# A change to a kernel

A Trainium2 kernel in Tile. Each change is traced through the code before it is run; then its result is given, and at the end why.

## The inputs

The reference program's inputs, by name, type and shape:

~~~text
L0_attn_u: float32 [2, 1024, 1024]
L0_attn_Lambda_ri: float32 [64, 2]
L0_attn_p_ri: float32 [64, 2]
L0_attn_q_ri: float32 [64, 2]
L0_attn_Vc_ri: float32 [64, 64, 2]
L0_attn_Ct_ri: float32 [1, 64, 2]
L0_attn_Bp: float32 [64, 1]
L0_attn_D: float32 [1]
L0_attn_log_step: float32 [1]
L0_ffn_gate_qweight: int32 [128, 2752]
L0_ffn_gate_scales: float32 [8, 2752]
L0_ffn_gate_qzeros: int32 [8, 344]
L0_ffn_gate_g_idx: int32 [1024]
L0_ffn_up_qweight: int32 [128, 2752]
L0_ffn_up_scales: float32 [8, 2752]
L0_ffn_up_qzeros: int32 [8, 344]
L0_ffn_up_g_idx: int32 [1024]
L0_ffn_down_qweight: int32 [344, 1024]
L0_ffn_down_scales: float32 [21, 1024]
L0_ffn_down_qzeros: int32 [21, 128]
L0_ffn_down_g_idx: int32 [2752]
~~~

## The kernel

This version passes the check below. Parts that the changes do not touch are left out, as marked.

~~~python
import math
from contextlib import ExitStack
import concourse.bass as bass
import concourse.tile as tile
from concourse import mybir
from concourse.masks import make_identity
from concourse._compat import with_exitstack
F32 = mybir.dt.float32
BF16 = mybir.dt.bfloat16
F16 = mybir.dt.float16
I32 = mybir.dt.int32
I8 = mybir.dt.int8
U8 = mybir.dt.uint8
U16 = mybir.dt.uint16
F32R = mybir.dt.float32r
AF = mybir.ActivationFunctionType
ALU = mybir.AluOpType
AX = mybir.AxisListType
ET = mybir.EngineType
PSUM = bass.MemoryType.PSUM
DRAM = bass.MemoryType.DRAM
P = 128
HID = 1024
INTER = 2752
TOK = 2048
TB = 512
NT = TB // P
NC = HID // P
NF = (INTER + P - 1) // P
GK = 8
GD = 21
TW = 6
WIDE = INTER // P
HALF = INTER - WIDE * P
WAVES = [list(range(3 * w, 3 * w + 3)) for w in range(5)] + [[15, 16], [17, 18], [19, 20]]
STEPS = [(w, g) for w in range(len(WAVES)) for g in range(GK)]
NH = HID // 512
EIGHT = 8.0
LIFT = 2.0**20
NST = 64
EPS = 1e-5
# ... lines 42 to 44 left out
ROUND = 12582912.0
def width(f):
    return min(P, INTER - f * P)
# ... lines 48 to 79 left out
):
# ... lines 81 to 83 left out
    const = ctx.enter_context(tc.tile_pool(name="const", bufs=1))
    small = ctx.enter_context(tc.tile_pool(name="small", bufs=2))
    xpool = ctx.enter_context(tc.tile_pool(name="x", bufs=10))
    xtpool = ctx.enter_context(tc.tile_pool(name="xT", bufs=1))
    hpool = ctx.enter_context(tc.tile_pool(name="h", bufs=2 * NF))
    wpool = ctx.enter_context(tc.tile_pool(name="w", bufs=5))
    bpool = ctx.enter_context(tc.tile_pool(name="bytes", bufs=6))
    qpool = ctx.enter_context(tc.tile_pool(name="q", bufs=4))
    gpool = ctx.enter_context(tc.tile_pool(name="g", bufs=3))
    hfpool = ctx.enter_context(tc.tile_pool(name="hf", bufs=3))
    ypool = ctx.enter_context(tc.tile_pool(name="y", bufs=4))
    ppool = ctx.enter_context(tc.tile_pool(name="ps", bufs=1, space=PSUM))
    dpool = ctx.enter_context(tc.tile_pool(name="dram", bufs=1, space=DRAM))
    turn_of = list(range(8))
    held = {}
    def bank(name, hold=False):
        i = next(i for i in turn_of if i not in held.values())
        turn_of.remove(i)
        turn_of.append(i)
        tile_ = ppool.tile([P, 512], F32, tag=f"bank{i}", name=name)
        if hold:
            held[id(tile_)] = i
        return tile_
    def acc(name):
        return bank(name, hold=True)
    def give_back(*tiles):
        for tile_ in tiles:
            i = held.pop(id(tile_))
            turn_of.remove(i)
            turn_of.append(i)
    def t4(name):
        return xpool.tile([P, HID], F32, tag="x", name=name)
    def t2(name, dt=F32):
        return hpool.tile([P, 512], dt, tag="h", name=name)
    ident = const.tile([P, P], F32, tag="ident", name="ident")
    make_identity(nc, ident)
    row_t = const.tile([P, 1], F32, tag="row", name="row_t")
    shift_t = const.tile([P, 1], I32, tag="shift", name="shift_t")
    def in_order_of_writing(f, *engines):
        start = len(nc.cur_bb.bb.instructions)
        got = f()
        written = list(nc.cur_bb.bb.instructions)
        for e in engines:
            last = next((i for i in reversed(written[:start]) if i.engine == e), None)
            for ins in written[start:]:
                if ins.engine == e:
                    if last is not None:
                        tc.add_manual_dep(
                            ins,
                            last.name,
                            mybir.DependencyInfo(
                                mybir.DependencyClass.NoSync, mybir.DependencyReason.DATA
                            ),
                            reason="order of writing",
                        )
                    last = ins
        return got
    x = {}
    ln = {}
    def load_x(b, src):
        x[b] = []
        for t in range(NT):
            xt = t4(f"x_{b}_{t}")
            nc.sync.dma_start(xt, src[t])
            x[b].append(xt)
    def rows_of(dram, b):
        return [dram[bass.ds(b * TB + t * P, P), :] for t in range(NT)]
    def moments(b, k):
        for _ in moments_by_tile(b, k):
            pass
    def moments_by_tile(b, k):
        name = f"{b}_{k}"
        stats = small.tile([P, NT, 2, 6], F32, tag="stats", name=f"stats_{name}")
        mv = small.tile([P, NT, 2], F32, tag="mv", name=f"mv_{name}")
        for t in range(NT):
            for i in range(2):
                nc.vector.bn_stats(stats[:, t, i, :], x[b][t][:, bass.ts(i, 512)])
            nc.vector.bn_aggr(mv[:, t, :], stats[:, t, :, :].rearrange("p a s -> p (a s)"))
            yield
        guess(b, k, mv)
    def guess(b, k, mv):
        name = f"{b}_{k}"
        ve = small.tile([P, NT], F32, tag="ve", name=f"ve_{name}")
        nc.vector.tensor_scalar(ve, mv[:, :, 1], EPS, None, ALU.add)
        r = small.tile([P, NT], F32, tag="r", name=f"r_{name}")
        half = small.tile([P, NT], I32, tag="half", name=f"half_{name}")
        nc.vector.tensor_scalar(half, ve.bitcast(I32), 1, None, ALU.logical_shift_right)
        nc.vector.tensor_scalar(
            r.bitcast(I32), half, -1.0, float(0x5F3759DF), ALU.mult, ALU.add
        )
        ln[b] = (mv, ve, r)
    def deviations(b, k, factor=1.0):
        mv, ve, r = ln.pop(b)
        e = small.tile([P, NT], F32, tag="e", name=f"e_{b}_{k}")
        for three in (3.0, 12.0, 768.0):
            nc.vector.tensor_tensor(e, r, r, ALU.mult)
            nc.vector.tensor_tensor(e, e, ve, ALU.mult)
            nc.vector.scalar_tensor_tensor(r, e, three, r, ALU.subtract, ALU.mult)
        nc.vector.tensor_scalar(r, r, -factor / 8192, None, ALU.mult)
        for t in range(NT):
            ln[b, t] = (mv[:, t, 0:1], r[:, t : t + 1], k)
        return r
    def normalized(b, t):
        m, r, k = ln[b, t]
        n = t4(f"xn_{b}_{k}_{t}")
        nc.vector.tensor_scalar(n, x[b][t], m, r, ALU.subtract, ALU.mult)
        return n
    def turned(n, name):
        ps = bank(name)
        for k in range(4):
            nc.tensor.transpose(ps[:, bass.ts(k, P)], n[:, bass.ts(k, P)], ident)
        return ps.rearrange("p (c t) -> p c t", c=4)
    pieces = {}
    def turn(b, t, n, half, by_pool=False):
        k = ln[b, t][2]
        if b not in pieces:
            pieces[b] = [
                xtpool.tile([P, NC, TB], dt, tag=f"xT{w}", name=f"xT{w}_{b}_{k}")
                for w, dt in (("h", F32R), ("l", F16))
            ]
        hi, lo = (a[:, 4 * half : 4 * half + 4, bass.ts(t, P)] for a in pieces[b])
        ps = turned(n, f"pt_{b}_{k}_{t}_{half}")
        if by_pool:
            both = gpool.tile([P, TB], F32, tag="g", name=f"turn_{b}_{k}_{t}_{half}")
            both = both.rearrange("p (c t) -> p c t", c=4)
            nc.scalar.copy(both, ps)
            nc.gpsimd.tensor_copy(hi, both)
            nc.gpsimd.tensor_tensor(lo, both, hi.bitcast(F32), ALU.subtract)
        else:
            nc.scalar.copy(hi, ps)
            nc.vector.tensor_tensor(lo, ps, hi.bitcast(F32), ALU.subtract)
    UNITS = 2 * WIDE + 1
    rat = const.tile([P, UNITS, GK], F32, tag="rat", name="rat")
    ratd = const.tile([P, NC, GD], F32, tag="ratd", name="ratd")
    s_gu = const.tile([P, UNITS, GK], F32, tag="s_gu", name="s_gu")
    s_dn = const.tile([P, NC, GD], F32, tag="s_dn", name="s_dn")
    z_dram = dpool.tile([2 * GK, INTER], I32, tag="z", name="z_dram")
    zd_dram = dpool.tile([GD, HID], I32, tag="zd", name="zd_dram")
    ok = const.tile([P, 8], F32, tag="ok", name="ok")
    flag = const.tile([1, 1], I32, tag="flag", name="flag")
    SEG = 8
    SEGD = 4
    def zero_words(which):
        if which:
            n = HID // 8 // SEGD
            z = t2("zq_1").bitcast(I32)[: GD * SEGD, :n]
            nc.sync.dma_start(z, down_qz.rearrange("g (s n) -> (g s) n", s=SEGD))
            return z
        n = INTER // 8 // SEG
        z = t2("zq_0").bitcast(I32)[:, :n]
        for i, src in enumerate((gate_qz, up_qz)):
            own = slice(GK * SEG * i, GK * SEG * (i + 1))
            nc.scalar.dma_start(z[own], src.rearrange("g (s n) -> (g s) n", s=SEG))
        return z
# ... lines 238 to 256 left out
    def zero_points(which, z):
        p, n = z.shape
        zi, tab = (t2(f"{a}_{which}").bitcast(I32)[:p, : 8 * n] for a in ("zi", "ztab"))
        unpacked_zeros(tab, z, zi)
        dst, seg = (zd_dram, SEGD) if which else (z_dram, SEG)
        nc.sync.dma_start(dst.rearrange("g (s n) -> (g s) n", s=seg), tab)
    def inverse(inv, s, name):
        sq = t2(f"sq_{name}")[:, : s.shape[1]]
        nc.vector.tensor_tensor(sq, s, s, ALU.mult)
        nc.vector.scalar_tensor_tensor(inv, sq, 2.0**-60, s, ALU.is_lt, ALU.add)
        nc.vector.reciprocal(inv, inv)
    def scale_rows(k0, k1, queue=nc.sync):
        n = k1 - k0
        row = t4(f"srow_{k0}") if n > 4 else t2(f"srow_{k0}")
        for m, src in enumerate((gate_s, up_s)):
            queue.dma_start(row[m * GK : (m + 1) * GK, : n * P], src[:, k0 * P : k1 * P])
        if k1 < WIDE:
            return row, None
        half = t2("srow_half")
        for m, src in enumerate((gate_s, up_s)):
            queue.dma_start(half[:GK, m * HALF : (m + 1) * HALF], src[:, WIDE * P :])
        return row, half
# ... lines 279 to 281 left out
        ps = bank(f"ps_s{k0}")
# ... lines 283 to 302 left out
        ps = bank("ps_d")
# ... lines 304 to 322 left out
    def in_range(s, col):
        n = s.shape[1]
        sq = t2(f"rs_{col}")[:, :n]
        nc.vector.tensor_tensor(sq, s, s, ALU.mult)
        for k, (op, lim) in enumerate(((ALU.is_ge, 2.0**-60), (ALU.is_le, 2.0**60))):
            t = t2(f"rg_{col}_{k}")[:, :n]
            nc.vector.tensor_scalar(t, sq, lim, None, op)
            nc.vector.tensor_reduce(ok[:, col + k : col + k + 1], t, AX.X, ALU.min)
    def in_order():
# ... lines 332 to 335 left out
        for dst, src, o in ((row_t, c_row, HID - 2), (shift_t.bitcast(F32), c_shift.bitcast(F32), HID - 1)):
            nc.sync.dma_start(ix[:, o : o + 1], src)
            nc.gpsimd.tensor_copy(dst, ix[:, o : o + 1])
        raw = ix.bitcast(I32)[:32, : 3 * P].rearrange("p (i k) -> p i k", i=3)
        nc.gpsimd.memset(raw, GD - 1)
        for i, src in enumerate((gate_idx, up_idx)):
            nc.sync.dma_start(raw[:GK, i, :], src.rearrange("(g k) -> g k", k=P))
        full = INTER // P
        nc.sync.dma_start(raw[:full, 2, :], down_idx[: full * P].rearrange("(g k) -> g k", k=P))
        nc.sync.dma_start(raw[full : full + 1, 2, : INTER - full * P], down_idx[full * P :].unsqueeze(0))
        f = t4("ixf")[:32, : 3 * P].rearrange("p (i k) -> p i k", i=3)
        nc.vector.tensor_copy(f, raw)
        nc.vector.tensor_scalar(f, f, float(GD - 1), None, ALU.min)
        want = small.tile([32, 1], F32, tag="want", name="want")
        nc.vector.tensor_scalar(want, row_t[:32], float(GD - 1), None, ALU.min)
        nc.vector.tensor_scalar(f, f, want, None, ALU.is_equal)
        nc.vector.tensor_reduce(
            ok[:GK, 4:5], f[:GK, 0:2].rearrange("p i k -> p (i k)"), AX.X, ALU.min
        )
        nc.vector.tensor_reduce(ok[: full + 1, 5:6], f[: full + 1, 2], AX.X, ALU.min)
        all_ok = small.tile([P, 1], F32, tag="all_ok", name="all_ok")
        nc.vector.tensor_reduce(all_ok, ok[:, 0:6], AX.X, ALU.min)
        ps = bank("ps_ok")
        nc.tensor.matmul(ps[:1, :1], all_ok, ok[:, 6:7], start=True, stop=True)
        nc.vector.tensor_scalar(flag, ps[:1, :1], P - 0.5, None, ALU.is_lt)
    def units(w):
        got = [2 * f + i for i in range(2) for f in WAVES[w]]
        return got + [2 * WIDE] * (w == len(WAVES) - 1)
    width_of = lambda w: len(units(w)) * P
    w_q = [
        dpool.tile([HID, width_of(w)], I8, tag=f"wq{w}", name=f"wq{w}") for w in range(len(WAVES))
    ]
    wd_q = [dpool.tile([INTER, 512], I8, tag=f"wdq{a}", name=f"wdq{a}") for a in range(NH)]
    def columns(w):
        f0, f1 = WAVES[w][0], WAVES[w][-1] + 1
        got = [(i, f0 * P, f1 * P) for i in range(2)]
        if w == len(WAVES) - 1:
            got += [(i, WIDE * P, INTER) for i in range(2)]
        o = 0
        for i, lo, hi in got:
            yield slice(o, o + hi - lo), i, lo, hi
            o += hi - lo
    first_tile = bpool.tile([P, width_of(0)], I8, tag="b", name="b_0_0")
    minus_128 = const.tile([P, 1], F32, tag="minus_128", name="minus_128")
    packed = {}
    NIBBLES = 0x78787878
    def fetch(w, queues=(nc.sync, nc.sync)):
        raw = t4(f"raw_{w}").bitcast(I32)[:, : width_of(w)]
        for own, i, lo, hi in columns(w):
            queues[i].dma_start(raw[:, own], (gate_qw, up_qw)[i][:, lo:hi])
        packed[w] = [raw, None]
    def fetch_zeros(w):
        z = t4(f"z_{w}").bitcast(I32)[:, : width_of(w)]
        for own, i, lo, hi in columns(w):
            src = z_dram[GK * i : GK * i + GK, lo:hi]
            nc.sync.dma_start(z[:, own], src.unsqueeze(1).to_broadcast([GK, 16, hi - lo]))
        packed[w][1] = z
    def first_zero_words():
        n = width_of(0) // 8
        z = t2("zq_first").bitcast(I32)[:, :n]
        for queue, (own, i, lo, hi) in zip((nc.sync, nc.scalar), columns(0)):
            own = slice(own.start // 8, own.stop // 8)
            src = (gate_qz, up_qz)[i][:, lo // 8 : hi // 8]
            wide = src.unsqueeze(1).to_broadcast([GK, 16, own.stop - own.start])
            queue.dma_start(z[:, own], wide)
        return z
    def first_split(zq):
        n = width_of(0)
        z, zi, even = (t4(f"{a}_w0").bitcast(I32)[:, :n] for a in ("z", "zi", "even"))
        raw = packed.pop(0)[0]
        unpacked_zeros(z, zq, zi)
        nc.vector.tensor_scalar(even, raw, 3, NIBBLES, ALU.logical_shift_left, ALU.bitwise_and)
        nc.vector.tensor_scalar(raw, raw, 1, NIBBLES, ALU.logical_shift_right, ALU.bitwise_and)
        for part in (even, raw):
            both = part.bitcast(U16)
            nc.vector.tensor_tensor(both, both, z.bitcast(U16), ALU.add)
        nc.vector.tensor_scalar(both, both, 0x8080, None, ALU.bitwise_xor)
        def rest():
            upper = even.bitcast(U16).rearrange("p (n k) -> p n k", k=2)[:, :, 1]
            nc.vector.tensor_scalar(upper, upper, 0x8080, None, ALU.bitwise_xor)
        def dequantize(j):
            q = qpool.tile([P, n], I8, tag="q", name=f"q_0_{j}")
            view = lambda a, dt: a.bitcast(dt).rearrange("p (n k) -> p k n", k=4)[:, j // 2, :]
            if j in (0, 2):
                nc.scalar.activation(q, view(even, U8), AF.Identity, bias=minus_128)
            else:
                nc.gpsimd.tensor_copy(q, view(raw if j % 2 else even, I8))
            nc.sync.dma_start(first_tile[j:P:8], q[: P // 8])
            nc.gpsimd.dma_start(w_q[0].rearrange("(r j) n -> j r n", j=8)[j], q)
        return rest, dequantize
    def signed_bytes(key, raw, even, z):
        nc.vector.tensor_scalar(even, raw, 3, NIBBLES, ALU.logical_shift_left, ALU.bitwise_and)
        yield
        nc.vector.tensor_scalar(raw, raw, 1, NIBBLES, ALU.logical_shift_right, ALU.bitwise_and)
        yield
        for part in (even, raw):
            both = part.bitcast(U16)
            nc.vector.tensor_tensor(both, both, z.bitcast(U16), ALU.add)
            yield
            nc.vector.tensor_scalar(both, both, 0x8080, None, ALU.bitwise_xor)
            yield
        view = lambda a: a.bitcast(I8).rearrange("p (n k) -> p k n", k=4)
        packed[key] = view(even), view(raw)
    def split(w):
        raw, z = packed[w]
        even = t4(f"even_{w}").bitcast(I32)[:, : width_of(w)]
        return signed_bytes(w, raw, even, z)
    def in_pieces(at, hooks_and_steps, pieces):
        held = {}
        def piece(last):
            def step():
                if not held:
                    held[0] = pieces()
                for _ in held[0]:
                    if not last:
                        break
            in_order_of_writing(step, ET.DVE)
        for i, (hooks, s) in enumerate(hooks_and_steps):
            last = i == len(hooks_and_steps) - 1
            at(hooks, s, lambda last=last: piece(last))
    def dequantize(w, j):
        q = qpool.tile([P, width_of(w)], I8, tag="q", name=f"q_{w}_{j}")
        nc.gpsimd.tensor_copy(q, packed[w][j % 2][:, j // 2, :])
        nc.sync.dma_start(w_q[w].rearrange("(r j) n -> j r n", j=8)[j], q)
        if j == 7:
            packed.pop(w)
    def fetch_down(a, rt):
        n = min(P, INTER // 8 - rt * P)
        cs = bass.ts(a, 512)
        both = t4(f"rawd_{a}_{rt}").bitcast(I32)[:n].rearrange("p (i n) -> p i n", i=2)
        nc.sync.dma_start(both[:, 0], down_qw[rt * P : rt * P + n, cs])
        z = t4(f"zd_{a}_{rt}").bitcast(I32)[:n, :512]
        g0 = 8 * rt
        full = min(8, GD - g0)
        src = zd_dram[g0 : g0 + full, cs]
        nc.sync.dma_start(z[: 16 * full], src.unsqueeze(1).to_broadcast([full, 16, 512]))
        if n > 16 * full:
            rest = n - 16 * full
            nc.sync.dma_start(z[16 * full :], zd_dram[GD - 1 : GD, cs].to_broadcast([rest, 512]))
        packed[a, rt] = (both, z)
    def split_down(a, rt):
        both, z = packed[a, rt]
        return signed_bytes((a, rt), both[:, 0], both[:, 1], z)
    def dequantize_down(a, rt, j):
        src = packed[a, rt][j % 2][:, j // 2, :]
        n = src.shape[0]
        q = qpool.tile([P, 512], I8, tag="q", name=f"qd_{a}_{rt}_{j}")[:n]
        nc.gpsimd.tensor_copy(q, src)
        rows = wd_q[a][8 * P * rt : 8 * P * rt + 8 * n]
        nc.sync.dma_start(rows.rearrange("(r j) n -> j r n", j=8)[j], q)
        if j == 7:
            packed.pop((a, rt))
    def first_weights(up, dn, at):
        for w in range(1, len(WAVES)):
            s0 = 8 * w - 12 if w != 2 else 7
            if w > 1:
                in_pieces(at, [(up, s0 - 1)], lambda w=w: split(w))
            else:
                both = lambda: [None for _ in split(1)]
                at(up, 0, lambda both=both: in_order_of_writing(both, *STARTING))
            if 1 < w < len(WAVES) - 1:
                both = lambda w=w: (fetch(w + 1), fetch_zeros(w + 1))
                at(up, s0, lambda both=both: in_order_of_writing(both, ET.SP))
            for j in range(8):
                s = s0 + j if w > 2 else j // 2 + s0 * (w - 1)
                at(up, s, lambda w=w, j=j: dequantize(w, j))
        s0 = len(STEPS) - 12
        when = lambda n: (up, s0 + n) if n < 12 else (dn, (5 * (n - 12)) // 6)
        for n in range(6 * 8):
            k, j = divmod(n, 8)
            a, rt = divmod(k, 3)
            if j == 0:
                at(*when(max(0, n - 7)), lambda a=a, rt=rt: fetch_down(a, rt))
                steps = [when(max(0, n - d)) for d in (4, 3, 3, 2, 1, 0)]
                in_pieces(at, steps, lambda a=a, rt=rt: split_down(a, rt))
            at(*when(n), lambda a=a, rt=rt, j=j: dequantize_down(a, rt, j))
    LOAD, MAKE = 4, 3
    queue = []
    for j in range(TOK // TB * 2):
        queue += [(j, "up", s) for s in range(len(STEPS))]
        queue += [(j, "down", d) for d in range(NH * NF)]
    loaded, made = {}, {}
    def load_bytes(i):
        j, stage, s = queue[i]
        if i == 0:
            loaded[i] = first_tile
            return
        if stage == "up":
            w, g = STEPS[s]
            loaded[i] = t = bpool.tile([P, width_of(w)], I8, tag="b", name=f"b_{j}_{s}")
            nc.sync.dma_start(t, w_q[w][bass.ts(g, P), :])
            return
        a, f = divmod(s, NF)
        loaded[i] = t = bpool.tile([P, 512], I8, tag="b", name=f"bd_{j}_{s}")
        m = width(f)
        for o in range(0, P, m):
            nc.sync.dma_start(t[o : o + m], wd_q[a][f * P : f * P + m, :])
    def make_weights(i):
        j, stage, s = queue[i]
        b = loaded.pop(i)
        made[i] = t = wpool.tile(list(b.shape), F32R, tag="w", name=f"w_{stage}_{j}_{s}")
        if j == 0 and stage == "up" and s > 2 and s % GK in (1, 2, 5):
            nc.scalar.copy(t, b)
        else:
            nc.gpsimd.tensor_copy(t, b)
    at_use = [0]
    def next_weights():
        i = at_use[0]
        at_use[0] += 1
        for k in range(LOAD) if i == 0 else ():
            load_bytes(k)
        for k in range(MAKE) if i == 0 else ():
            make_weights(k)
        if i + LOAD < len(queue):
            load_bytes(i + LOAD)
        if i + MAKE < len(queue):
            make_weights(i + MAKE)
        return made.pop(i)
    h = {}
    def scaled(on_act, dst, src, sc):
        if on_act:
            nc.scalar.activation(dst, src, AF.Copy, scale=sc)
        else:
            nc.vector.tensor_tensor(dst, src, sc.to_broadcast([P, TB]), ALU.mult)
    def gate_up(j, b, hooks):
        hi, lo = pieces[b]
        ps = {}
        for s, (wi, g) in enumerate(STEPS):
            w = next_weights()
            for hook in hooks.get(s, ()):
                hook()
            fs = WAVES[wi]
            n = len(fs)
            order = [(2 * f + i, i * n + u) for u, f in enumerate(fs) for i in range(2)]
            if wi == len(WAVES) - 1:
                order.append((2 * WIDE, 2 * n))
            early = len(order) // 2
            turns = [(k, pos, k == 1) for k in range(2) for pos in range(early)]
            turns += [(k, pos, k == 0) for k in (1, 0) for pos in range(early, len(order))]
            for k, pos, done in turns:
                unit, col = order[pos]
                if g == 0 and unit not in ps:
                    ps[unit] = acc(f"pg_{j}_{unit}")
                p = ps[unit]
                weights = w[:, bass.ts(col, P)]
                if k == 0:
                    weights = weights.bitcast(BF16).rearrange("p (n k) -> p k n", k=2)[:, 1, :]
                nc.tensor.matmul(
                    p,
                    weights,
                    (lo, hi)[k][:, g, :],
                    start=(g == 0 and not done),
                    stop=(g == GK - 1 and done),
# ... lines 589 to 606 left out
    def gated(j, f, pg, pu):
        g = gpool.tile([P, TB], F32, tag="g", name=f"g_{j}_{f}")
        nc.scalar.activation(g, pg, AF.Silu, scale=rat[:, 2 * f, GK - 1 :])
        hf = hfpool.tile([P, TB], F32, tag="hf", name=f"hf_{j}_{f}")
        last = rat[:, 2 * f + 1, GK - 1 :]
        nc.vector.scalar_tensor_tensor(hf, pu, last, g, ALU.mult, ALU.mult)
        hi = hpool.tile([P, TB], F32R, tag="h", name=f"hh_{j}_{f}")
        nc.gpsimd.tensor_copy(hi, hf)
        lo = hpool.tile([P, TB], F32R, tag="h", name=f"hl_{j}_{f}")
        nc.gpsimd.tensor_tensor(lo, hf, hi.bitcast(F32), ALU.subtract)
        h[f] = (hi, lo)
    def gated_half(j, p):
        last = rat[:, 2 * WIDE, GK - 1 :]
        low, high = slice(0, HALF), slice(HALF, P)
        g = gpool.tile([P, TB], F32, tag="g", name=f"g_{j}_half")
        nc.scalar.activation(g[high], p[low], AF.Silu, scale=last[low])
        hf = hfpool.tile([P, TB], F32, tag="hf", name=f"hf_{j}_half")
        nc.vector.scalar_tensor_tensor(hf[high], p[high], last[high], g[high], ALU.mult, ALU.mult)
        both = hpool.tile([P, TB], F32R, tag="h", name=f"hb_{j}")
        nc.vector.tensor_copy(both[high], hf[high])
        nc.vector.tensor_tensor(both[low], hf[high], both[high].bitcast(F32), ALU.subtract)
        h[WIDE] = (both,)
    yT = {}
    def down(j, b, hooks):
        steps = [(a, f) for a in range(NH) for f in range(NF)]
        for d, (a, f) in enumerate(steps):
# ... lines 633 to 637 left out
            for c in range(4):
                for k, part in enumerate(reversed(h[f])):
                    nc.tensor.matmul(
                        ps[c],
# ... lines 642 to 650 left out
                elif f == NF - 1:
                    y = ypool.tile([P, TB], F32, tag="y", name=f"y_{j}_{a}_{c}")
# ... lines 653 to 656 left out
    def back(b, a, t):
        ps = bank(f"pb_{b}_{a}_{t}")
        for c in range(4):
            nc.tensor.transpose(ps[:, bass.ts(c, P)], yT[a, c][:, bass.ts(t, P)], ident)
        part = x[b][t][:, bass.ts(a, 512)]
        nc.vector.tensor_tensor(part, part, ps, ALU.add)
    near = const.tile([P, 4, P], F32, tag="near", name="near")
    after = const.tile([P, 4, P], F32, tag="after", name="after")
    ahead = const.tile([P, 4, P], F32, tag="ahead", name="ahead")
    middle = const.tile([P, 2, P], F32, tag="middle", name="middle")
    k_dram = dpool.tile([1, P - 1 + HID], F32, tag="k", name="k_dram")
    s4 = {}
    def s4_poles():
# ... lines 670 to 672 left out
        def tiny(n=1, dt=F32):
            used[0] += n
            return free[:, used[0] - n : used[0]].bitcast(dt)
        vec = tiny(8).rearrange("p (v c) -> p v c", c=2)
        vcr = vc[:, 0:2, :].rearrange("p c m -> p (c m)")[:, : 2 * NST]
        for o in (0, NST):
            for i, src in enumerate((lam_ri, p_ri, q_ri, ct_ri[0])):
                nc.sync.dma_start(vec[o : o + NST, i, :], src)
            nc.sync.dma_start(vcr[o : o + NST, :], vc_ri.rearrange("n m c -> n (m c)"))
# ... lines 682 to 755 left out
        v = tiny(8).rearrange("p (k c) -> p k c", c=2)
        for j, val in enumerate((bv, vec[:, 1, :])):
            swap = tiny(2)
            nc.vector.tensor_copy(swap[:, 0:1], val[:, 1:2])
            nc.vector.tensor_scalar(swap[:, 1:2], val[:, 0:1], -1.0, None, ALU.mult)
            yield
            for i, src in enumerate((3, 2)):
                o = v[:, 2 * i + j, :]
                nc.vector.tensor_scalar(o, val, vec[:, src, 0:1], None, ALU.mult)
# ... lines 765 to 771 left out
    def s4_roots():
        work = t4("s4_work")
        used = [0]
        def tiny(n):
            used[0] += n
            return work[:, used[0] - n : used[0]]
# ... lines 778 to 783 left out
        ps = bank("s4_sums")
# ... lines 785 to 794 left out
        hc, hs = half[:, 0, :], half[:, 1, :]
        a = {k: sums[:, :, i] for i, k in enumerate(("00r", "00i", "01r", "01i", "10r", "10i", "11r", "11i"))}
        tmp = {}
        def op(o, l, r, f):
            if o not in tmp:
                tmp[o] = tiny(NC)
            nc.gpsimd.tensor_tensor(tmp[o], l, r, f)
            return tmp[o]
        mul, add, sub = ALU.mult, ALU.add, ALU.subtract
        yield
        yield
# ... lines 806 to 826 left out
        se = tiny(16).rearrange("p (i r) -> p i r", i=2)
        for i, (x0, x1, f) in enumerate(((fr, fi, sub), (fi, fr, add))):
            yield
            nc.gpsimd.tensor_tensor(m0, ec, wide(x0), mul)
# ... lines 831 to 836 left out
    def s4_response():
# ... lines 838 to 853 left out
        nc.gpsimd.tensor_tensor(m0, m0, m1, ALU.add)
        nc.gpsimd.tensor_tensor(m2, m2, m3, ALU.subtract)
        yield
        ps = bank("s4_k")
        for i, part in enumerate((m0, m2)):
            table = tables[i].rearrange("p (a r) -> p r a", r=8)[:, 0, :]
            nc.tensor.matmul(ps[:, :8], table, part, start=(i == 0), stop=(i == 1))
# ... lines 861 to 866 left out
    def s4_toeplitz():
# ... lines 868 to 880 left out
        for i in range(NH):
# ... lines 882 to 886 left out
            if i:
                nc.vector.tensor_copy(dst, ps)
            else:
                nc.scalar.copy(dst, ps)
        blocks = whole.rearrange("p (d m) -> p d m", d=NC)
        yield
        nc.gpsimd.tensor_copy(near[:, 0:3], blocks[:, 0:3])
        nc.gpsimd.tensor_copy(near[:, 3], blocks[:, 4])
        for dst, d in ((after, 3), (ahead, 1)):
            yield
            own = dst[:, 0:3]
            nc.gpsimd.tensor_tensor(own, blocks[:, d : d + 5 : 2], blocks[:, 2:7:2], ALU.subtract)
            yield
            nc.gpsimd.tensor_tensor(dst[:, 3], dst[:, 2], dst[:, 1], ALU.subtract)
            nc.gpsimd.tensor_tensor(dst[:, 2], dst[:, 0], dst[:, 1], ALU.subtract)
        for i in range(2):
            src = blocks[:, 2 + 4 * i]
            nc.gpsimd.tensor_tensor(middle[:, i], src, blocks[:, 4], ALU.subtract)
    def s4_tables():
        yield from s4_poles()
        yield
        yield from s4_roots()
        yield
        yield from s4_response()
        yield
        yield from s4_toeplitz()
    S4_PIECES = 63
    def convolve(b, t, s, name):
        sums = ypool.tile([P, TB], F32, tag="y", name=f"sums_{name}")
        sums = sums.rearrange("p (c t) -> p c t", c=4)
        quad = ypool.tile([P, TB], F32, tag="y", name=f"quad_{name}")
# ... lines 918 to 921 left out
        def product(dst, lhsT, rhs, start=False, stop=False):
            nc.tensor.matmul(dst, lhsT, rhs, start=start, stop=stop, skip_group_check=True)
        for o in range(2):
# ... lines 925 to 934 left out
            product(flat[:, 2], mine[:, 1], ahead[:, 0], stop=(o == 0))
            both = bank(f"pb_{name}_{o}")
            if o == 0:
                product(both[:, :P], sums[:, 0], near[:, 2], start=True, stop=True)
            else:
                for y in range(2):
                    product(flat[:, 2 * y + 1], s[:, 2 - 2 * y], after[:, 2 + y])
                    product(flat[:, 2 * y], s[:, 3 - 2 * y], ahead[:, 2 + y], stop=(y == 1))
                twice = both.rearrange("p (y m) -> p y m", y=4)
                product(twice[:, 0], sums[:, 1], middle[:, 0], start=True)
                product(twice[:, 1], sums[:, 0], middle[:, 1])
# ... lines 946 to 953 left out
            if o == 0:
                part = part[:, 1]
                add = both[:, :P].unsqueeze(1).to_broadcast([P, 2, P])
                nc.vector.tensor_tensor(part, part, add, ALU.add)
            else:
                add = twice[:, 0:2].unsqueeze(2).to_broadcast([P, 2, 2, P])
                nc.vector.tensor_tensor(part, part, add, ALU.add)
                add = twice[:, 2:4].unsqueeze(1).to_broadcast([P, 2, 2, P])
                nc.vector.tensor_tensor(part, part, add, ALU.add)
    def turn_whole(n, name):
        s = t4(name).rearrange("p (c t) -> p c t", c=NC)
        for half in range(2):
            ps = turned(n[:, bass.ts(half, 512)], f"{name}_{half}")
            dst = s[:, 4 * half : 4 * half + 4, :]
            if half:
                nc.vector.tensor_copy(dst, ps)
            else:
                nc.scalar.copy(dst, ps)
        return s
    def general():
        w_f = [
            dpool.tile([P, 2, NC, width(f)], F32, tag=f"wf{f}", name=f"wf{f}") for f in range(NF)
        ]
        wd_f = [dpool.tile([width(f), HID], F32, tag=f"wdf{f}", name=f"wdf{f}") for f in range(NF)]
        def one_hot(dst, idx_dram, n, groups, packed, name):
            raw = t4(f"ix_{name}")
            i = raw[:, :n].bitcast(I32)
            nc.sync.dma_start(i, idx_dram.partition_broadcast(P))
            f = t4(f"if_{name}")[:, :n]
            nc.vector.tensor_copy(f, i)
            neg = raw[:, :n]
            nc.vector.tensor_scalar(neg, f, 0.0, float(groups), ALU.is_lt, ALU.mult)
            nc.vector.tensor_tensor(f, f, neg, ALU.add)
            nc.vector.tensor_scalar(f, f, 0.0, float(groups - 1), ALU.max, ALU.min)
            if packed:
                f = f.rearrange("p (r j) -> p j r", j=NC)
                dst = dst.rearrange("p (j r) -> p j r", j=NC)
            nc.vector.tensor_scalar(dst, f, row_t, None, ALU.is_equal)
        def gather_table(dst, s_dram, z_dram, groups, n, name):
# ... lines 993 to 1006 left out
            for k in range(1, 3):
                for lo in range(k, 3):
                    rows = slice(32 * lo, 32 * lo + 32)
                    nc.vector.tensor_tensor(s[rows, :], s[rows, :], dst[rows, :], ALU.subtract)
                    nc.vector.tensor_copy(dst[rows, :], s[rows, :])
        def table(s_dram, z_dram, groups, n, name):
            tab = t2(f"tab_{name}").bitcast(BF16)
            gather_table(tab[:, :n], s_dram, z_dram, groups, n, name)
            return tab
        def weights(part, lhsT_of, rhs_of, n, parts, name):
            view = lambda ps: ps[: part.shape[0], : n * parts]
            for what, rows, op in (("z", slice(96, P), ALU.subtract), ("s", slice(0, 96), ALU.mult)):
                ps = bank(f"p{what}_{name}")
                for k in range(parts):
# ... lines 1021 to 1027 left out
                    )
                src = part.bitcast(I32) if what == "z" else part
                nc.vector.tensor_tensor(part, src, view(ps), op)
        oh = []
        for i, ix in enumerate((gate_idx, up_idx)):
            o = t2(f"oh_{i}").bitcast(BF16)
            one_hot(o, ix, HID, GK, True, f"{i}")
            oh.append(o)
        for f in range(NF):
            m = width(f)
            if f % TW == 0:
                c0 = f * P
                n = min(TW * P, INTER - c0)
                tabs = [
                    table(sc[:, c0 : c0 + n], qz[:, c0 // 8 : (c0 + n) // 8], GK, n, f"{f}_{i}")
                    for i, (sc, qz) in enumerate(((gate_s, gate_qz), (up_s, up_qz)))
                ]
            col = (f % TW) * P
            for i, src in enumerate((gate_qw, up_qw)):
                qw = t2(f"qw_{f}_{i}").bitcast(I32)[:, :m]
                nc.sync.dma_start(qw, src[:, f * P : f * P + m])
# ... lines 1049 to 1096 left out
        def packed_rows(n, t, xt, name):
            for half in range(2):
                ps = bank(f"{name}_{t}_{half}")
                for k in range(4):
                    src = n.rearrange("p (r j) -> p j r", j=NC)[:, 4 * half + k, :]
                    nc.tensor.transpose(ps[:, bass.ts(k, P)], src, ident)
                for k in range(4):
                    nc.vector.tensor_copy(xt[4 * half + k][:, bass.ts(t, P)], ps[:, bass.ts(k, P)])
        def feed_forward(b, k):
# ... lines 1106 to 1111 left out
            for f in range(NF):
# ... lines 1113 to 1126 left out
                g = gpool.tile([P, TB], F32, tag="g", name=f"gf_{b}_{k}_{f}")
# ... lines 1128 to 1148 left out
        for _ in s4_tables():
            pass
        for b in range(TOK // TB):
            load_x(b, rows_of(u, b))
            feed_forward(b, 1)
# ... lines 1154 to 1159 left out
            feed_forward(b, 3)
            for t, dst in enumerate(rows_of(out, b)):
                nc.sync.dma_start(dst, x[b][t])
            x.pop(b)
    x_dram = [dpool.tile([P, HID], F32, tag=f"xs{t}", name=f"xs{t}") for t in range(TOK // P)]
    saved = lambda b: x_dram[b * NT : (b + 1) * NT]
    JOBS = [(0, 1), (1, 1), (0, 3), (1, 3), (2, 1), (3, 1), (2, 3), (3, 3)]
    def fast():
        for j, (b, k) in enumerate(JOBS):
            prev = JOBS[j - 1] if j else None
            after = JOBS[j + 1] if j + 1 < len(JOBS) else None
            up, dn = {}, {}
            def at(hooks, s, f):
                hooks.setdefault(s, []).append(f)
            if prev:
# ... lines 1175 to 1177 left out
                if pk == 1:
                    late = 34 if j == 1 else 0
                    at(up, 4, lambda: moments(pb, 2))
                    at(up, 5, lambda: deviations(pb, 2))
                    s4x, s4n = {}, {}
                    def norm(t):
                        s4n[t] = normalized(pb, t)
                    def swap(t):
                        s4x[t] = turn_whole(s4n.pop(t), f"st_{pb}_{t}")
                    parts = {}
                    def conv(t):
                        parts[t] = convolve(pb, t, s4x.pop(t), f"{pb}_{t}")
                        next(parts[t])
                    for t in range(NT):
                        at(up, late + 8 + 4 * t, lambda t=t: norm(t))
                        at(up, late + 10 + 4 * t, lambda t=t: swap(t))
                        at(up, late + 12 + 4 * t, lambda t=t: conv(t))
                        at(up, late + 13 + 4 * t, lambda t=t: next(parts[t], None))
                    at(up, late + 27, lambda: moments(pb, 3))
                    at(up, late + 28, lambda: deviations(pb, 3, LIFT))
                    def save():
                        for t, dst in enumerate(saved(pb)):
                            nc.sync.dma_start(dst, x[pb][t])
                    at(up, late + 28, save)
                else:
                    def store():
                        for t, dst in enumerate(rows_of(out, pb)):
                            nc.sync.dma_start(dst, x[pb][t])
                        x.pop(pb)
                    at(up, 4, store)
            if j == 0:
                rows = {3: srow_next}
                for first_use, s, k0, k1 in ((5, 0, 3, 9), (14, 6, 9, 15), (30, 11, 15, WIDE)):
                    if k0 > 3:
                        load = lambda k0=k0, k1=k1: rows.update({k0: scale_rows(k0, k1)})
                        at(up, s, lambda load=load: in_order_of_writing(load, ET.SP))
                    at(up, first_use, lambda k0=k0, k1=k1: scales(k0, k1, rows.pop(k0)))
                at(up, 40, scales_down)
                zeros = lambda: zero_points(1, zeros_down)
                at(up, 12, lambda: in_order_of_writing(zeros, ET.DVE, ET.SP))
                for c in range(2, NC):
                    more = lambda c=c: rows_by_chunk(c)
                    at(up, c - 2, lambda more=more: in_order_of_writing(more, *STARTING))
                first_weights(up, dn, at)
            if j == 1:
                tables = s4_tables()
                for i in range(S4_PIECES):
                    piece = lambda: in_order_of_writing(lambda: next(tables, None), ET.DVE)
                    at(up, 1 + 42 * i // S4_PIECES, piece)
            if j == 2:
                at(up, 30, in_order)
            if after:
                ab, ak = after
                if ak == 1:
                    at(up, 55 if j == 0 else 6, lambda: load_x(ab, rows_of(u, ab)))
                    if j == 0:
                        steps = [(dn, d) for d in range(3, 8)]
                        in_pieces(at, steps, lambda: moments_by_tile(ab, 1))
                        newton = lambda: deviations(ab, 1, LIFT)
                        at(dn, 8, lambda: in_order_of_writing(newton, ET.DVE))
                    else:
                        both = lambda: moments(ab, 1)
                        at(up, 44, lambda: in_order_of_writing(both, ET.DVE))
                        at(up, 45, lambda: deviations(ab, 1, LIFT))
                an = {}
                pool = j == 0
                def anorm(t):
                    an[t] = normalized(ab, t)
                o = 9 if j == 0 else 0
                for t in range(NT):
                    at(dn, o + 1 + 4 * t, lambda t=t: anorm(t))
                    at(dn, o + 2 + 4 * t, lambda t=t: turn(ab, t, an[t][:, :512], 0, by_pool=pool))
                    at(dn, o + 4 + 4 * t, lambda t=t: turn(ab, t, an[t][:, 512:], 1, by_pool=pool))
            o, gap = (27, 3) if j == 0 else (21, 4)
            at(dn, o, lambda: load_x(b, rows_of(u, b) if k == 1 else saved(b)))
            for t in range(NT):
                at(dn, o + 5 + gap * t, lambda t=t: back(b, 0, t))
            gate_up(j, b, up)
            down(j, b, dn)
        b = JOBS[-1][0]
        for t, dst in enumerate(rows_of(out, b)):
            back(b, 1, t)
            nc.sync.dma_start(dst, x[b][t])
    STARTING = ET.Activation, ET.DVE, ET.SP
    first = {}
    def first_moments(between):
        stats = small.tile([P, NT, 2, 6], F32, tag="stats", name="stats_0_1")
        mv = small.tile([P, NT, 2], F32, tag="mv", name="mv_0_1")
        scratch = t4("scratch")
        squares = small.tile([P, 2], F32, tag="squares", name="squares")
        for i, t in enumerate((1, 3)):
            mean = mv[:, t, 0:1]
            nc.scalar.activation(scratch, x[0][t], AF.Copy, scale=1.0 / HID, accum_out=mean)
            nc.scalar.activation(
                scratch, x[0][t], AF.Square, bias=mean, scale=-1.0, accum_out=squares[:, i : i + 1]
            )
        for t in (0, 2):
            for i in range(2):
                nc.vector.bn_stats(stats[:, t, i, :], x[0][t][:, bass.ts(i, 512)])
            nc.vector.bn_aggr(mv[:, t, :], stats[:, t, :, :].rearrange("p a s -> p (a s)"))
            between[t]()
        nc.vector.tensor_scalar(mv[:, 1:4:2, 1], squares, 1.0 / HID, None, ALU.mult)
        guess(0, 1, mv)
        return mv, scratch
    def first_rows(t, lo, hi):
        half = lo // 512
        if lo % 512 == 0:
            first[t, half] = t2(f"xn_0_1_{t}_{half}")
        n = first[t, half][:, lo - 512 * half : hi - 512 * half]
        m, r, _ = ln[0, t]
        src = first["x"][t][:, lo:hi]
        if t % 2 or half:
            nc.scalar.activation(n, src, AF.Identity, bias=first["bias"][:, t : t + 1], scale=r)
        else:
            nc.vector.tensor_scalar(n, src, m, r, ALU.subtract, ALU.mult)
    def first_turn(c):
        if c == 0:
            pieces[0] = [
                xtpool.tile([P, NC, TB], dt, tag=f"xT{w}", name=f"xT{w}_0_1")
                for w, dt in (("h", F32R), ("l", F16))
            ]
        hi, lo = (a[:, c, :] for a in pieces[0])
        ps = bank(f"pt_0_1_{c}")
        for t in range(NT):
            src = first[t, c // 4][:, bass.ts(c % 4, P)]
            nc.tensor.transpose(ps[:, bass.ts(t, P)], src, ident)
        nc.scalar.copy(hi, ps)
        nc.vector.tensor_tensor(lo, ps, hi.bitcast(F32), ALU.subtract)
    def rows_by_chunk(c):
        if c < 4:
            first_rows(2 * c - 4, 512, HID)
        first_turn(c)
    def keep_warm(n, src=None):
        ps = bank("warm")
        for k in range(n):
            nc.tensor.transpose(ps[:, :P], ident if src is None else src[:, :P], ident)
    def start():
        zq = first_zero_words()
        first["x"] = x[0] = [t4(f"x_0_{t}") for t in range(NT)]
        fetch(0, (nc.sync, nc.scalar))
        for t, src in enumerate(rows_of(u, 0)):
            (nc.sync, nc.scalar)[t % 2].dma_start(x[0][t], src)
        nc.gpsimd.memset(minus_128, -128.0)
        warm = small.tile([P, 1], F32, tag="warm", name="warm")
        nc.scalar.activation(warm, minus_128, AF.Silu)
        srow = scale_rows(0, 3)
        zeros = zero_words(0)
        zeros_down = zero_words(1)
        rest, dequantize_first = first_split(zq)
        for j in (1, 3, 5, 7):
            dequantize_first(j)
        mv, scratch = first_moments({0: rest, 2: lambda: zero_points(0, zeros)})
        for j in (4, 6, 0, 2):
            dequantize_first(j)
        fetch(1)
        rows_next = scale_rows(3, 9)
        keep_warm(18, scratch)
        bias = small.tile([P, NT], F32, tag="bias", name="bias")
        r = deviations(0, 1, LIFT)
        nc.vector.scalar_tensor_tensor(bias, mv[:, :, 0], -1.0, r, ALU.mult, ALU.mult)
        first["bias"] = bias
        for t in range(NT):
            first_rows(t, 0, P)
        first_turn(0)
        keep_warm(6)
        for t in range(NT):
            first_rows(t, P, 512)
        scales(0, 3, srow)
        first_turn(1)
        for t in (1, 3):
            first_rows(t, 512, HID)
        fetch_zeros(1)
        fetch(2)
        fetch_zeros(2)
        return rows_next, zeros_down
    srow_next, zeros_down = in_order_of_writing(start, *STARTING, ET.PE)
    x.pop(0)
    fast()
    x.clear()
    other = nc.values_load(flag)
    with tc.If(other > 0):
        general()
_INS = [
    "L0_attn_u",
    "L0_attn_Lambda_ri",
    "L0_attn_p_ri",
    "L0_attn_q_ri",
    "L0_attn_Vc_ri",
    "L0_attn_Ct_ri",
    "L0_attn_Bp",
    "L0_attn_D",
    "L0_attn_log_step",
    "L0_ffn_gate_qweight",
    "L0_ffn_gate_scales",
    "L0_ffn_gate_qzeros",
    "L0_ffn_gate_g_idx",
    "L0_ffn_up_qweight",
    "L0_ffn_up_scales",
    "L0_ffn_up_qzeros",
    "L0_ffn_up_g_idx",
    "L0_ffn_down_qweight",
    "L0_ffn_down_scales",
    "L0_ffn_down_qzeros",
    "L0_ffn_down_g_idx",
]
_OUTS = [((2, 1024, 1024), "float32")]
def _constants():
    import numpy as _np
    L = HID
# ... lines 1387 to 1406 left out
def kernel(**inputs):
# ... lines 1408 to 1416 left out
    for name, a in given.items():
        arrays[f"in_{name}_dram"] = a
        args.append(
            nc.dram_tensor(
# ... lines 1421 to 1423 left out
    for i, (shape, dtype) in enumerate(_OUTS):
        dt = _mybir.dt.from_np(_np.dtype(dtype))
        args.append(nc.dram_tensor(f"out_{i}_dram", shape, dt, kind="ExternalOutput").ap())
# ... lines 1427 to 1432 left out
~~~

## The check

Each version is built for the chip and then run in the instruction-level simulator with its race detector on. The run must end, and the outputs must be finite and agree with the reference within bounds. A version can fail by a data race, a semaphore race, a deadlock, NaN or inf, wrong values, a read of memory that it has not written, or a refusal by the build. The simulator fills memory that was never written with NaN and refuses most reads of bytes that still belong to an earlier tile. Tile gives a tile its slot at its first write; tiles of one tag take their slots in the order in which the code first writes them, while other ready work may be reordered; a deadlock over slots is found when the kernel is built. The race detector takes semaphore waits and drains, with what follows from them, as order. Queue order serves between TensorE's matmuls and transposes, except in the row-tile case below; on another engine it does not order a compute instruction's write after an earlier compute instruction's read, whatever the distance. It also counts as data races, when nothing orders them, two engines on one PSUM bank and 32-partition quadrant, reads included; two matmuls from different row tiles of one tiling mode into one bank and quadrant; and two Pool instructions in which different Q7 cores both read or both write the same 16 partitions, the cores being counted from each operand's start partition. A wait on an engine's compute instruction covers its earlier compute instructions. Most reads of SBUF or PSUM bytes last written under another tensor's name are refused, padding included.

## Change 1, to the kernel above

~~~diff
--- before.py
+++ after.py
@@ -424,6 +424,8 @@
             nc.gpsimd.dma_start(w_q[0].rearrange("(r j) n -> j r n", j=8)[j], q)
         return rest, dequantize
     def signed_bytes(key, raw, even, z):
+        view = lambda a: a.bitcast(I8).rearrange("p (n k) -> p k n", k=4)
+        packed[key] = view(even), view(raw)
         nc.vector.tensor_scalar(even, raw, 3, NIBBLES, ALU.logical_shift_left, ALU.bitwise_and)
         yield
         nc.vector.tensor_scalar(raw, raw, 1, NIBBLES, ALU.logical_shift_right, ALU.bitwise_and)
@@ -434,8 +436,6 @@
             yield
             nc.vector.tensor_scalar(both, both, 0x8080, None, ALU.bitwise_xor)
             yield
-        view = lambda a: a.bitcast(I8).rearrange("p (n k) -> p k n", k=4)
-        packed[key] = view(even), view(raw)
     def split(w):
         raw, z = packed[w]
         even = t4(f"even_{w}").bitcast(I32)[:, : width_of(w)]
@@ -487,18 +487,15 @@
             packed.pop((a, rt))
     def first_weights(up, dn, at):
         for w in range(1, len(WAVES)):
-            s0 = 8 * w - 12 if w != 2 else 7
-            if w > 1:
-                in_pieces(at, [(up, s0 - 1)], lambda w=w: split(w))
-            else:
-                both = lambda: [None for _ in split(1)]
-                at(up, 0, lambda both=both: in_order_of_writing(both, *STARTING))
+            late = w > 5
+            s0 = (8 * w - 8, 43 - 7 * (7 - w))[late]
+            in_pieces(at, [(up, s0 + d) for d in (0, 0, 1, 1, 2, 2)], lambda w=w: split(w))
             if 1 < w < len(WAVES) - 1:
                 both = lambda w=w: (fetch(w + 1), fetch_zeros(w + 1))
-                at(up, s0, lambda both=both: in_order_of_writing(both, ET.SP))
-            for j in range(8):
-                s = s0 + j if w > 2 else j // 2 + s0 * (w - 1)
-                at(up, s, lambda w=w, j=j: dequantize(w, j))
+                at(up, s0 + 1, lambda both=both: in_order_of_writing(both, ET.SP))
+            for i, k in enumerate((0, 2, 4, 6, 1, 3, 5, 7)):
+                s = s0 + 1 + (i if late else i // 2)
+                at(up, s, lambda w=w, k=k: dequantize(w, k))
         s0 = len(STEPS) - 12
         when = lambda n: (up, s0 + n) if n < 12 else (dn, (5 * (n - 12)) // 6)
         for n in range(6 * 8):
@@ -1301,8 +1298,14 @@
         for t in range(NT):
             src = first[t, c // 4][:, bass.ts(c % 4, P)]
             nc.tensor.transpose(ps[:, bass.ts(t, P)], src, ident)
-        nc.scalar.copy(hi, ps)
-        nc.vector.tensor_tensor(lo, ps, hi.bitcast(F32), ALU.subtract)
+        if c < 5:
+            nc.scalar.copy(hi, ps)
+            nc.vector.tensor_tensor(lo, ps, hi.bitcast(F32), ALU.subtract)
+        else:
+            both = gpool.tile([P, TB], F32, tag="g", name=f"turn_0_1_{c}")
+            nc.scalar.copy(both, ps)
+            nc.gpsimd.tensor_copy(hi, both)
+            nc.gpsimd.tensor_tensor(lo, both, hi.bitcast(F32), ALU.subtract)
     def rows_by_chunk(c):
         if c < 4:
             first_rows(2 * c - 4, 512, HID)
~~~

### Trace

1. Hunks in order.
 - `signed_bytes`: `packed[key] = view(even), view(raw)` moves to before the first DVE instruction. It touches only the Python dict.
 - `first_weights`: new `s0`, six pieces over `s0` to `s0+2` for every wave, `fetch(w + 1)` at `s0 + 1`, and conversions in the order 0, 2, 4, 6, 1, 3, 5, 7 from `s0 + 1`. It touches tag "x" (10 slots), tag "q", and the DRAM tiles `w_q[w]`.
 - `first_turn`: for c of 5 to 7, an extra tile of tag "g" (3 slots), a ScalarE copy out of PSUM, and two Pool instructions that write `hi` and `lo`.

2. Does the moved assignment lose the raw and zero tiles? `split` runs `raw, z = packed[w]` when `pieces()` is called. The generator body replaces `packed[w]` only at its first next, and `raw` and `z` are by then arguments. For `split_down`, `both, z` are likewise bound before the body. A `break` out of `for _ in held[0]` leaves the generator alive, since `held[0]` keeps it. This hunk closes.

3. Which piece performs what? Pieces 1 to 5 each advance one yield: even shift, raw shift, even add, even xor, raw add. Piece 6 is `last` and runs the raw xor to the end. With deltas 0, 0, 1, 1, 2, 2, the even bytes are complete after piece 4 at `s0+1`, and the raw bytes after piece 6 at `s0+2`.

4. Does a conversion read bytes before they are split? Hooks run in the order of registration, and `in_pieces` registers before the `dequantize` loop. Wave 1, `s0 = 0`: step 1 runs pieces 3 and 4, then k = 0 and 2 (even). Step 2 runs pieces 5 and 6, then k = 4 and 6. Step 3 runs k = 1 and 3 (raw), step 4 runs k = 5 and 7. Late waves have k = 1 at `s0+5`. `if j == 7: packed.pop(w)` comes with the last k, so no later lookup misses. This order is sound.

5. Are the words fetched before the split? `fetch(1)`, `fetch_zeros(1)`, `fetch(2)` and `fetch_zeros(2)` are in `start`. Wave 3 is fetched at step 9 and split at 16; wave 6 is fetched at 33 and split at 36; wave 7 is fetched at 37 and split at 43. Each comes earlier in the code.

6. Do the writes of `w_q[w]` come before the loads that read them? In `gate_up`, `w = next_weights()` is called, and only afterwards `for hook in hooks.get(s, ())`. In job 0, `at_use` equals s. Call i issues `load_bytes(i + LOAD)` with `LOAD` 4. Call 0 also loads 0 to 3, all of wave 0.
 - Call 4 issues `load_bytes(8)`: `STEPS[8]` is w = 1, g = 0, so it is `nc.sync.dma_start(t, w_q[1][bass.ts(0, P), :])`, rows 0 to 127.
 - Rows are written as `w_q[w].rearrange("(r j) n -> j r n", j=8)[j]`: conversion j writes rows j, 8 + j, 16 + j and so on. The load of 128 rows therefore needs all eight conversions.
 - By step 4 above, k = 5 and 7 of wave 1 are hooks of step 4, after call 4.
 So rows 5, 7, 13, 15 and so on of `w_q[1]` have no writer before that load in the code.

7. Could another writer or dependency cover those rows? `w_q[1]` is a `dpool.tile` with its own tag; its only printed writer is `dequantize(1, j)`, the direct write in `first_split` going to `w_q[0]`. Dependencies follow the traced order, so a later write can only be made to wait for the earlier load; it cannot become that load's producer. The removed code placed conversion j of wave 1 at `j // 2`, ending at step 3, just ahead of call 4.

8. Do other waves share it? The last hook allowed is step 8w − 5. Wave 2: `s0 = 8`, last at 12, load 16 at call 12, late. Wave 3: last at 20, load 24 at call 20, late. Wave 5: last at 36, load 40 at call 36, late. Wave 6: `s0 = 36`, last at 44, load 48 at call 44, late. Wave 7: `s0 = 43`, last at 51, load 56 at call 52, in time. Waves 1 to 6 each miss by one step.

9. Could the build stop earlier, over slots of tag "x"? Around step 8 the live tiles are `raw_2`, `z_2`, `srow_9`, `even_2`, then `raw_3` and `z_3`: six of ten. Around step 37 they are `raw_6`, `z_6`, `even_6`, `raw_7`, `z_7`: five. The tiles of wave 1 end with step 4. The load of `b_0_8` waits on no hook of step 4, so the late write's wait on it closes no cycle.

10. The `first_turn` branch: Pool reads `both` in SBUF, not PSUM, where the Trainium skill bars it; ScalarE reads the bank. Chunk 5 is written at step 3 and first read by matmuls with g = 5 at step 5; chunk 7 at step 5 and read at step 7. `hi` is written by Pool before `lo` reads it. Legal and ordered.

11. Weighing. The missing rows are certain on every schedule, because the traced order itself puts the load first. The bytes are int8, so NaN in an output is a less likely first sign, and finite wrong values would appear only if the unwritten read were let through. The forecast is that the load of `b_0_8` reads rows of `w_q[1]` that nothing has written, and the check stops there.

Verdict before the run: it reads memory that it has not written, or goes out of bounds (chance of passing: 4 in 100).

### Result

The version read memory that it had not written, or went out of bounds.

~~~text
RuntimeError: Attempt to read data for DRAM tensor wq1_109 accessed memory that's partially uninitialized
~~~

## Trying a fix

Steps 6 to 8 found it: `wq1_109` is `w_q[1]`, partially uninitialized because conversions 5 and 7 follow the load of `b_0_8`. Waves 1 to 6 need conversions one step earlier, so even bytes must be complete at `s0`; wave 1 cannot lower `s0` below 0.

~~~diff
--- before.py
+++ after.py
@@ -490,10 +490,10 @@
             late = w > 5
             s0 = (8 * w - 8, 43 - 7 * (7 - w))[late]
-            in_pieces(at, [(up, s0 + d) for d in (0, 0, 1, 1, 2, 2)], lambda w=w: split(w))
+            in_pieces(at, [(up, s0 + d) for d in (0, 0, 0, 0, 1, 1)], lambda w=w: split(w))
             if 1 < w < len(WAVES) - 1:
                 both = lambda w=w: (fetch(w + 1), fetch_zeros(w + 1))
                 at(up, s0 + 1, lambda both=both: in_order_of_writing(both, ET.SP))
             for i, k in enumerate((0, 2, 4, 6, 1, 3, 5, 7)):
-                s = s0 + 1 + (i if late else i // 2)
+                s = s0 + (i if late else i // 2)
                 at(up, s, lambda w=w, k=k: dequantize(w, k))
         s0 = len(STEPS) - 12
~~~

Four pieces finish the even bytes at `s0`, two finish the raw bytes at `s0 + 1`, and raw conversions start at `s0 + 2` or later. Waves 1 to 5 end at step 8w − 5, wave 6 at 43 and wave 7 at 50, each before its first load. Tile counts stay the same, and tag "x" keeps free slots around step 8. The remaining risk is a fault in `first_turn` or over slots that the first message hid. Chance of passing: 85 in 100.

The patched version passed the check.

The run confirms that starting the conversions at `s0`, with the split finished one step earlier, removes the unwritten read; the patched version was not run on a chip. This is a cure. It gives up spreading the split over three steps: four of the six pieces now fall in step `s0`. The `first_turn` hunk was not run alone. "must be complete at `s0`" holds for wave 1 while `i // 2` keeps two conversions a step; for waves 2 to 6 it is too strong, since `s0` itself could have been lowered by one. The slot forecast assumes that left-out lines add no "x" tiles. The first message could not have hidden a deadlock over slots in change 1, because the build finds one and that version got as far as the run.

## Why change 1 failed

The rule comes from `gate_up`: `w = next_weights()` runs before the hooks of its step and prefetches `LOAD` calls ahead, so the hooks that write a wave must end by step 8w − 5. Before the change they did: wave 1 ended at step 3, wave 2 at 10 and later waves at 8w − 5.

A chip would be harmed too (not run): Tile derives dependencies from the traced order, so the late writes come after the load, and the matmuls would take stale bytes as weights.

The trace in hindsight. Step 6 decided it and holds, and step 8 extends it rightly to waves 2 to 6.

The message settles step 9's doubt whether the build stops earlier over slots, and step 11's between an unwritten read and finite wrong values. The trace named no second fault, and the pass of the patched version showed none. Step 7's single writer and step 9's slot counts assume that the left-out lines add none; the message bears step 7 out.

To carry over. When a change moves producer hooks in a software pipeline, compare the last producer's step with the call that issues the prefetch, counting the prefetch distance and whether the load precedes the hooks within a step. Do it for each wave, since waves 1 to 6 missed by one here and wave 7 did not.
